# A change to a kernel

A Trainium2 kernel in raw Bass. Each change is traced through the code before it is run; then its result is given, and at the end why.

## The inputs

From the reference program:

~~~python
kernel_name = 'mk_gnn_preln_d1_gnn_r64_586c95'
~~~

The reference program's inputs, by name, type and shape:

~~~text
x: float32 [100000, 160]
src: int32 [25000]
dst: int32 [25000]
edge_attr_3: float32 [25000, 3]
edge_attr_64: float32 [25000, 64]
L0_gnn_W_skip0: float32 [64, 96]
L0_gnn_W_skip1: float32 [32, 32]
L0_gnn_W_nl0: float32 [64, 64]
L0_gnn_W_nl1: float32 [32, 32]
L0_gnn_W_fc1: float32 [64, 64]
L0_gnn_W_fc2: float32 [64, 224]
L0_gnn_W_out_s: float32 [96, 96]
L0_gnn_W_out_v: float32 [128, 32]
~~~

## The kernel

This version passes the check below. Parts that the changes do not touch are left out, as marked.

~~~python
from contextlib import ExitStack
import concourse.bass as bass
from concourse import mybir
ALU = mybir.AluOpType
ACT = mybir.ActivationFunctionType
F32 = mybir.dt.float32
F16 = mybir.dt.float16
BF16 = mybir.dt.bfloat16
I32 = mybir.dt.int32
AX_X = mybir.AxisListType.X
P = 128
EPS = 1e-5
def gnn_layer(nc, x, src, dst, edge_vec, edge_feat_t, w_skip0, w_skip1, w_nl0, w_nl1,
              w_fc1, w_fc2, w_out_s, w_out_v, out):
    N, F = x.shape
    S = w_skip0.shape[0]
    V = w_skip1.shape[0]
    SG = w_skip0.shape[1]
    W = w_fc2.shape[1]
    Z = SG + 3 * V
    assert (S, V, F, SG, W) == (64, 32, 160, 96, 224)
    ET, NT = src.shape
    GE = 4
    NG = NT // GE
    EF = w_fc1.shape[0]
    assert NT % GE == 0
    G = 8
    MN = P * G
    NM = -(-N // MN)
    LAST_P = (N - (NM - 1) * MN) // G
    assert N % G == 0
    BPM = G // 2
    NB = NM * BPM
    CAP = P // 2
    BR, BLOCK, BATCH = 20, 10, 5
    W_EVEN, W_ODD, SHARE, ROUND = 2.0 ** 4, 2.0 ** -12, 2.0 ** 16, 1.5 * 2.0 ** 23
    assert NT % BR == 0 and BR == 2 * BLOCK and BLOCK * ET < 2048 and ET * NT < 2 ** 15
    MW = 200
    LOCAL, NODE = Z, Z + 1
    TU = SG + 6 * V
    TS = 256
    messages = nc.dram_tensor("messages", (1 + ET * NT, MW), F32).ap()
    with ExitStack() as ctx:
        def sb(name, shape, dt=F32):
            return ctx.enter_context(nc.sbuf_tensor(name, shape, dt))
        def sem(name):
            return ctx.enter_context(nc.semaphore(name))
        ident = sb("ident", [P, P])
        tri_before = sb("tri_before", [ET, ET], F16)
        tri_rest = sb("tri_rest", [ET, ET], F16)
# ... lines 51 to 89 left out
        most_i = sb("most_i", [ET, 1], I32)
        wsk_a = sb("wsk_a", [P, SG + 2 * V])
        wsk_z = sb("wsk_z", [P, 4 * V])
        wnl_a = sb("wnl_a", [P, S + 2 * V])
        wnl_z = sb("wnl_z", [P, 4 * V])
        wfc1 = sb("wfc1", [2 * EF, 2 * EF])
        wfc2 = sb("wfc2", [2 * EF, W])
        wo_s = sb("wo_s", [S + V, SG])
        wo_v = sb("wo_v", [P, 2 * V])
        wo_u = sb("wo_u", [P, 2 * V])
# ... lines 100 to 102 left out
        both = sb("both", [ET, 2, BATCH])
# ... lines 104 to 108 left out
        D = 4
# ... lines 110 to 113 left out
        U, XU = 4, 8
        LV = 16
        SEED = 1597463007.0
        xb = sb("xb", [P, XU, G, F])
        n_stat = sb("n_stat", [P, 2, U * G, 6])
        n_sum = sb("n_sum", [P, 2, 5, U * G])
        n_seed = sb("n_seed", [P, 2, U * G], I32)
        n_step = sb("n_step", [P, 2, 2, U * G])
        n_rstd = sb("n_rstd", [P, 2, U * G])
        n_bias = sb("n_bias", [P, 2, U * G])
        nn = sb("nn", [P, 2, 2, F, 4])
        with ExitStack() as msg_ctx:
            def sb_msg(name, shape, dt=F32):
                return msg_ctx.enter_context(nc.sbuf_tensor(name, shape, dt))
            dst_g = sb_msg("dst_g", [P, D, GE], I32)
            xg = sb_msg("xg", [P, D, GE, F])
            ef = sb_msg("ef", [2 * EF, 2, 2 * ET])
            e_stat = sb_msg("e_stat", [ET, D, GE, 6])
            e_sum = sb_msg("e_sum", [ET, D, 5, GE])
            e_rstd = sb_msg("e_rstd", [ET, D, GE])
            e_bias = sb_msg("e_bias", [ET, D, GE])
            hn = sb_msg("hn", [ET, 2, F, GE])
            ht = sb_msg("ht", [P, 2, GE * ET])
            hz = sb_msg("hz", [P, 2, ET])
            hid = sb_msg("hid", [2 * EF, 2 * ET])
            w_sb = sb_msg("w_sb", [ET, 2, GE, W])
            tp = sb_msg("tp", [ET, 2, GE, 2 * TU])
            xvh = sb_msg("xvh", [ET, GE, 3, V])
            dot = sb_msg("dot", [ET, 2, GE, V])
            w4xv = sb_msg("w4xv", [ET, GE, 3, V])
            cr_a = sb_msg("cr_a", [ET, GE, 3, V])
            cr_b = sb_msg("cr_b", [ET, GE, 3, V])
            tpt = sb_msg("tpt", [P, 2, 3 * ET])
        RC = 10
        NC = NT // RC
        CREDIT = 2 * RC
        again = sb("again", [ET, 2, RC, MW])
        rel = sb("rel", [ET, 2, RC])
        macro_base = sb("macro_base", [ET, 1])
        iota_key = sb("iota_key", [ET, MN])
        key_hot = sb("key_hot", [ET, 2, MN])
        slot_m = sb("slot_m", [P, U, BPM], I32)
        mg = sb("mg", [P, U, BPM, MW])
        hot = sb("hot", [P, 2, BPM, P])
        nt_a = sb("nt_a", [P, 2, 4 * P])
        nt_z = sb("nt_z", [P, 2, P])
        sg = sb("sg", [P, 2, 4, V])
        ob = sb("ob", [P, U, G, F])
        s_in = sem("s_in")
        s_pad = sem("s_pad")
        s_w = sem("s_w")
        s_clr = sem("s_clr")
        s_const = sem("s_const")
        s_gp_steps = sem("s_gp_steps")
        s_dve_steps = sem("s_dve_steps")
        s_tab = sem("s_tab")
        s_sqrt = sem("s_sqrt")
        s_wready = sem("s_wready")
        s_row0 = sem("s_row0")
        s_held = sem("s_held")
        b_hot = sem("b_hot")
        b_pre = sem("b_pre")
        b_rank = sem("b_rank")
        b_off = sem("b_off")
        b_slot = sem("b_slot")
        b_split = sem("b_split")
        b_share = sem("b_share")
        b_dec = sem("b_dec")
        b_empty = sem("b_empty")
        b_const = sem("b_const")
        b_tab = sem("b_tab")
        b_rows_sb = sem("b_rows_sb")
        b_most = sem("b_most")
        b_fin = sem("b_fin")
        b_free = sem("b_free")
        b_last = sem("b_last")
        b_table = sem("b_table")
        e_idx = sem("e_idx")
        e_x = [sem(f"e_x{b}") for b in range(D)]
        e_f = [sem("e_f0"), sem("e_f1")]
        e_dot = sem("e_dot")
        e_cross = sem("e_cross")
        e_hu = sem("e_hu")
        e_fix = sem("e_fix")
        e_sums = sem("e_sums")
        e_var = sem("e_var")
        e_pw = sem("e_pw")
        e_ln = sem("e_ln")
        e_norm = sem("e_norm")
        e_t = sem("e_t")
        e_ht = sem("e_ht")
        e_h1 = sem("e_h1")
        e_hid = sem("e_hid")
        e_w = sem("e_w")
        e_wsb = sem("e_wsb")
        e_xs = sem("e_xs")
        e_px = sem("e_px")
        e_w4xv = sem("e_w4xv")
        e_gp = sem("e_gp")
        e_tp = sem("e_tp")
        e_tt = sem("e_tt")
        e_ttsb = sem("e_ttsb")
        e_m = sem("e_m")
        e_msb = sem("e_msb")
        e_st = [sem("e_st0"), sem("e_st1")]
        class Nodes:
            def __init__(self, name):
                self.x = [sem(f"{name}_x{u}") for u in range(XU)]
                self.idx = sem(f"{name}_idx")
                self.g = [sem(f"{name}_g{u}") for u in range(U)]
                self.root = sem(f"{name}_root")
                self.ln = sem(f"{name}_ln")
                self.norm = sem(f"{name}_norm")
                self.norm_d = sem(f"{name}_norm_d")
                self.t = sem(f"{name}_t")
                self.ht = sem(f"{name}_ht")
                self.hot = sem(f"{name}_hot")
                self.z = sem(f"{name}_z")
                self.sg = sem(f"{name}_sg")
                self.fs = sem(f"{name}_fs")
                self.mul = sem(f"{name}_mul")
                self.res = sem(f"{name}_res")
                self.st = [sem(f"{name}_st{u}") for u in range(U)]
        FIRST, SECOND, OPEN, ROUNDS = "first", "second", "open", "rounds"
        main = Nodes("n")
        redo = Nodes("r")
        r_iota = sem("r_iota")
        r_key = sem("r_key")
        r_m = [sem("r_m0"), sem("r_m1")]
        r_rel = sem("r_rel")
        r_base = sem("r_base")
        r_used = sem("r_used")
        weight_loads = [(wfc2[0:EF, :], w_fc2), (wfc2[EF:2 * EF, :], w_fc2)]
        for j in range(2):
            part = slice(EF * j, EF * j + EF)
            weight_loads.append((wfc1[part, part], w_fc1))
        weight_loads += [(wo_s[:, :], w_out_s), (wo_u[S:2 * S, V:2 * V], w_out_v[0:S, :]),
                         (wo_u[0:2 * V, 0:V], w_out_v[S:S + 2 * V, :]),
                         (wsk_a[0:S, 0:SG], w_skip0), (wnl_a[0:S, 0:S], w_nl0)]
        for j in range(2):
            weight_loads.append((wo_v[2 * V * j:2 * V * j + 2 * V, V * j:V * j + V], w_out_v[S:S + 2 * V, :]))
            rows = slice(S + V * j, S + V * j + V)
            weight_loads += [(wsk_a[rows, SG + V * j:SG + V * j + V], w_skip1),
                             (wnl_a[rows, S + V * j:S + V * j + V], w_nl1)]
        for j in range(4):
            cols = slice(V * j, V * j + V)
            weight_loads += [(wsk_z[j:P:4, cols], w_skip1), (wnl_z[j:P:4, cols], w_nl1)]
        def wait(eng, s, value):
            if not (isinstance(value, int) and value <= 0):
                eng.wait_ge(s, value)
        def earlier(q, b, depth, per):
            return q // depth * per if isinstance(q, int) else (q - b) * (per // depth)
        def edge_tiles(eng, body):
            def round_b(q):
                for k in range(BR):
                    body(q * BR + k, k, q)
            round_b(0)
            with eng.Fori(1, NT // BR - 1) as q:
                round_b(q)
            round_b(NT // BR - 1)
        def tile_exists(t):
            return not isinstance(t, int) or 0 <= t < NT
        def groups(eng, body):
            loops = (NG - 3 - D) // D
            for q in range(D):
                body(q, q % D)
            with eng.Fori(0, loops) as r:
                for b in range(D):
                    body(D * r + (D + b), b)
            for q in range(D * (loops + 1), NG + 3):
                body(q, q % D)
        def within(q):
            return not isinstance(q, int) or 0 <= q < NG
        def chunks(eng, body):
            with eng.Fori(0, NC // 2) as r:
                body(2 * r, 0)
                body(2 * r + 1, 1)
        def macros(eng, body):
            full = (NM - 4 - XU) // XU
            for i in range(XU):
                body(i, i % XU)
            with eng.Fori(0, full) as r:
                for u in range(XU):
                    body(XU * r + (XU + u), u)
            for i in range(XU + XU * full, NM):
                body(i, i % XU)
        def macro_exists(i):
            return not isinstance(i, int) or 0 <= i < NM
        with ExitStack() as psum_ctx:
            def ps(name, shape, dt=F32):
                return psum_ctx.enter_context(nc.psum_tensor(name, shape, dt))
            bank = [ps(f"bank{i}", [P, 1024]) for i in range(4)]
            p_cnt = [bank[0][0:ET, 512 * j:512 * j + NB] for j in range(2)]
            p_tab = [bank[1][:, 0:NB], bank[2][:, 0:NB]]
            p_t = bank[0][:, 0:GE * ET]
            p_h = p_t[:, 0:2 * ET]
            p_tz = bank[0][:, 512:512 + ET]
            p_w = bank[1][0:ET, :].rearrange("p (t c) -> p t c", c=TS)[:, :, 0:W]
            p_x = bank[2][0:ET, :].rearrange("p (t c) -> p t c", c=TS)[:, :, 0:F]
            p_xs = p_x[:, :, 0:S]
            p_xv = p_x[:, :, S:F].rearrange("p t (i k) -> p t i k", i=3)
            p_m = bank[3][0:ET, 0:2 * (V + Z)].rearrange("p (t c) -> p t c", c=V + Z)
            p_tt = bank[3][:, 512:512 + 3 * ET]
            q_t = [bank[0][:, 0:512], bank[0][:, 512:1024]]
            q_tz = [bank[1][:, 0:P], bank[1][:, 512:512 + P]]
            q_z = [bank[2 + h][:, :].rearrange("p (t c) -> p t c", c=TS) for h in range(2)]
            block = psum_ctx.enter_context(nc.Block())
            @block.sync
            def _(sp):
                sp.dma_start(src_i[:], src).then_inc(s_in, 16)
                sp.dma_start(vec[:], edge_vec).then_inc(s_in, 16)
                sp.wait_ge(s_pad, 1)
                sp.dma_start(dst_i[0:ET, :], dst).then_inc(s_in, 16)
                sp.wait_ge(s_clr, 1)
                for to, of in weight_loads:
                    sp.dma_start(to, of).then_inc(s_w, 16)
                sp.dma_start(messages[0:1, :], row0[:, :]).then_inc(s_row0, 16)
                def store_msgs(p, b):
                    sp.wait_ge(e_fix, p + 1)
                    rows = messages[bass.ds(p * (GE * ET) + 1, GE * ET), :]
                    sp.dma_start(rows.rearrange("(t p) c -> p t c", p=ET), msg[:, b, :, 0:MW]).then_inc(e_st[b], 16)
                def load_f(q, c):
                    wait(sp, e_h1, q - 1)
                    sp.dma_start(ef[:, c, :], edge_feat_t[bass.ds(q * (2 * EF), 2 * EF), :]).then_inc(e_f[c], 16)
                load_f(0, 0)
                def round_e(q, b):
                    if within(q + 1):
                        load_f(q + 1, 1 - b % 2)
                    if within(q - 3):
                        store_msgs(q - 3, 1 - b % 2)
                def nodes(n, every, parts=(FIRST, SECOND, OPEN, ROUNDS)):
                    def load_x(i, u):
                        rows = x[bass.ds(i * MN, MN), :].rearrange("(p g) f -> p g f", g=G)
                        sp.dma_start(xb[:, u, :, :], rows).then_inc(n.x[u], 16)
                    def load_last(u):
                        rows = x[(NM - 1) * MN:N, :].rearrange("(p g) f -> p g f", g=G)
                        sp.dma_start(xb[0:LAST_P, u, :, :], rows).then_inc(n.x[u], 16)
                    def store_o(i, u):
                        sp.wait_ge(n.res, i + 1)
                        if isinstance(i, int) and i == NM - 1:
                            rows = out[(NM - 1) * MN:N, :].rearrange("(p g) f -> p g f", g=G)
                            sp.dma_start(rows, ob[0:LAST_P, u % U, :, :]).then_inc(n.st[u % U], 16)
                        else:
                            rows = out[bass.ds(i * MN, MN), :].rearrange("(p g) f -> p g f", g=G)
                            sp.dma_start(rows, ob[:, u % U, :, :]).then_inc(n.st[u % U], 16)
                    if OPEN in parts:
                        for i in range(XU):
                            load_x(i, i)
                    if ROUNDS not in parts:
                        return
                    def round_n(i, u):
                        if macro_exists(i - 1):
# ... lines 366 to 368 left out
                        elif macro_exists(i + 7) and macro_exists(i - 1):
                            load_x(i + 7, (u + 7) % XU)
                        if every:
                            def chunk(k, b):
                                sp.wait_ge(r_used, RC * (i * NC + k - 1) + CREDIT)
                                rows = messages[bass.ds(k * (RC * ET) + 1, RC * ET), :]
                                sp.dma_start(again[:, b, :, :], rows.rearrange("(t p) c -> p t c", p=ET)
                                             ).then_inc(r_m[b], 16)
# ... lines 377 to 379 left out
                    for u in range(U):
                        sp.wait_ge(n.st[u], 16 * len(range(u, NM, U)))
                nodes(main, False, (OPEN,))
                groups(sp, round_e)
                nodes(main, False, (ROUNDS,))
                sp.wait_ge(b_fin, 1)
                with sp.If(sp.value_load(most_i[0:1, 0:1]) > CAP):
                    nodes(redo, True)
            @block.gpsimd
            def _(pool):
                pool.memset(dst_i[:], 0).then_inc(s_pad, 1)
                pool.memset(neg_half[:], -0.5).then_inc(s_const, 1)
                pool.memset(ident[:], 0.0).then_inc(s_gp_steps, 1)
                pool.memset(tri_before[:], 0.0).then_inc(s_gp_steps, 1)
                pool.memset(tri_rest[:], 0.0).then_inc(s_gp_steps, 1)
# ... lines 395 to 397 left out
                pool.wait_ge(s_gp_steps, 3)
                pool.affine_select(out=ident[:], in_=ident[:], compare_op=ALU.not_equal, fill=1.0, base=0,
                                   pattern=[[-1, P]], channel_multiplier=1).then_inc(s_const, 1)
                pool.affine_select(out=tri_before[:], in_=tri_before[:], compare_op=ALU.is_ge, fill=1.0, base=0,
# ... lines 402 to 404 left out
                def gathers(q, b):
                    wait(pool, e_norm, q - D + 1)
                    pool.wait_ge(e_idx, q + 1)
                    pool.sem_inc(s_held, 1)
                    for t in range(GE):
                        pool.indirect_dma_start(xg[:, b, t, :], None, x[:, :],
                                                bass.IndirectOffsetOnAxis(ap=dst_g[:, b, t:t + 1], axis=0)
                                                ).then_inc(e_x[b], 16)
                def scales(q, b):
                    pool.wait_ge(e_var, q + 1)
                    pool.tensor_tensor(e_rstd[:, b, :], e_sum[:, b, 4, :], neg_half[0:ET, 0:GE], ALU.pow).then_inc(e_pw, 1)
# ... lines 416 to 450 left out
                def round_e(q, b):
# ... lines 452 to 455 left out
                    if within(q - 1):
# ... lines 457 to 462 left out
                        pool.tensor_tensor(cr_a[:, :, 2, :], w4xv[:, :, 0, :],
                                           h[:, :, 1:2].to_broadcast((ET, GE, V)), ALU.mult).then_inc(e_gp, 1)
                def nodes(n, every):
                    def fetch(i, u):
                        m = u % U
                        wait(pool, n.z, 2 * (i - U) + 2)
                        pool.wait_ge(n.idx, i + 1)
                        pool.sem_inc(s_held, 1)
                        for k in range(BPM):
                            pool.indirect_dma_start(mg[:, m, k, :], None, messages[:, :],
                                                    bass.IndirectOffsetOnAxis(ap=slot_m[:, m, k:k + 1], axis=0)
                                                    ).then_inc(n.g[m], 16)
                    if not every:
                        fetch(0, 0)
                        fetch(1, 1)
                    def round_n(i, u):
                        if macro_exists(i + 2) and not every:
                            fetch(i + 2, (u + 2) % XU)
                    macros(pool, round_n)
# ... lines 482 to 485 left out
                pool.wait_ge(e_st[1], 16 * (NG // 2))
                nodes(main, False)
                pool.wait_ge(b_fin, 1)
                with pool.If(pool.value_load(most_i[0:1, 0:1]) > CAP):
                    pool.iota(iota_i[:], pattern=[[1, 4], [G, P]], base=0, channel_multiplier=0).then_inc(r_iota, 1)
                    nodes(redo, True)
            @block.vector
            def _(dve):
                steps = [0]
                def link(ins):
                    steps[0] += 1
                    ins.then_inc(s_dve_steps, 1)
                    dve.wait_ge(s_dve_steps, steps[0])
                for t in (wfc1, wo_v, wo_u, wsk_a, wsk_z, wnl_a, wnl_z, row0, zeros_w):
                    last = dve.memset(t[:], 0.0)
                link(last)
# ... lines 502 to 506 left out
                def rows_of(q, b):
                    wait(dve, e_x[b], earlier(q, b, D, 64))
                    dve.tensor_copy(dst_g[:, b, :], dst_i[:, bass.ds(q * GE, GE)]).then_inc(e_idx, 1)
# ... lines 510 to 537 left out
                def shift(bias, sums, rstd):
                    return dve.scalar_tensor_tensor(out=bias, in0=sums[:, 2, :], scalar=-0.5, in1=rstd,
                                                    op0=ALU.mult, op1=ALU.mult)
                def shift_e(q, b):
                    dve.wait_ge(e_pw, q + 1)
                    shift(e_bias[:, b, :], e_sum[:, b, :, :], e_rstd[:, b, :]).then_inc(e_ln, 1)
                def stats_e(q, b):
                    dve.wait_ge(e_x[b], earlier(q, b, D, 64) + 64)
                    wait(dve, e_norm, q - D + 1)
                    layer_norm(xg[0:ET, b, :, :], e_stat[:, b, :, :], e_sum[:, b, :, :], e_sums, 3 * q, e_var)
                dve.memset(empty[:, 0, :], 0.0)
                link(dve.memset(empty[:, 1, :], 0.5))
                def bins_of(t, k):
                    wait(dve, b_tab, t - BR + 1)
                    dve.tensor_scalar(bin_hot[:, k, :], iota_bin[0:ET, :], bin_of[:, bass.ds(t, 1)],
                                      weight[:, bass.ds(t, 1)], ALU.is_equal, ALU.mult).then_inc(b_hot, 1)
# ... lines 554 to 608 left out
                for j in range(2):
                    same, cross = slice(2 * V * j, 2 * V * j + V), slice(2 * V * j + V, 2 * V * j + 2 * V)
                    dve.tensor_scalar(wo_v[same, :], wo_v[same, :], 1.0 / 64.0, None, ALU.mult)
                    last = dve.tensor_scalar(wo_v[cross, :], wo_v[cross, :], 1.5 ** 0.5 / 64.0, None, ALU.mult)
                dve.tensor_scalar(wsk_a[:, SG:F], wsk_a[:, SG:F], 0.5, None, ALU.mult)
                last = dve.tensor_scalar(wsk_z[:], wsk_z[:], 0.5, None, ALU.mult)
                last.then_inc(s_wready, 1)
                dve.wait_ge(b_tab, NT)
# ... lines 617 to 645 left out
                def products(p, c):
# ... lines 647 to 656 left out
                    dve.tensor_tensor(xvh[:], h3.to_broadcast((ET, GE, 3, V)), p_xv, ALU.mult).then_inc(e_dot, 1)
                    parts = tp[:, c, :, SG:SG + 6 * V].rearrange("p t (i k) -> p t i k", i=3)
                    dve.tensor_tensor(tp[:, c, :, :].rearrange("p t (j k) -> p t j k", j=2)[:, :, :, 0:S],
                                      w[:, :, 0:2 * S].rearrange("p t (j k) -> p t j k", j=2),
# ... lines 661 to 679 left out
                def complete(p, c):
                    h3 = hat[:, bass.ds(p * GE, GE), 0:3].unsqueeze(3).to_broadcast((ET, GE, 3, V))
                    v = msg[:, c, :, SG:Z].rearrange("p t (i k) -> p t i k", i=3)
                    dve.wait_ge(e_msb, 2 * p + 2)
                    wait(dve, e_fix, p)
                    dve.tensor_tensor(hu[:], msg[:, c, :, Z:Z + V].unsqueeze(2).to_broadcast((ET, GE, 3, V)), h3,
                                      ALU.mult).then_inc(e_hu, 1)
                    dve.wait_ge(e_hu, p + 1)
                    dve.tensor_tensor(v, v, hu[:], ALU.add)
                    dve.tensor_copy(msg[:, c, :, LOCAL:NODE + 1], place_of[:, bass.ds(p * GE, GE), :]).then_inc(e_fix, 1)
                def round_e(q, b):
# ... lines 691 to 702 left out
                    if isinstance(q, int) and q == NG:
                        nodes(main, False, (FIRST,))
                    if isinstance(q, int) and q == NG + 2:
                        nodes(main, False, (SECOND, OPEN))
                def nodes(n, every, parts=(FIRST, SECOND, OPEN, ROUNDS)):
                    def stats_n(i, u, first=0, last=G):
                        if first == 0:
                            dve.wait_ge(n.x[u], earlier(i, u, XU, 16) + 16)
                        for g in range(first, last):
                            done = dve.bn_stats(n_stat[:, u // U, u % U * G + g, :], xb[:, u, g, :])
                        if last == G and (u % U == U - 1 or isinstance(i, int) and i == NM - 1):
                            done.then_inc(n.root, 1)
                    def level(i, u):
                        return (i - u) * (LV // U) + u // U * LV
                    def spread(i, u):
                        b, base = u // U, level(i, u)
                        stat, sums = n_stat[:, b, :, :], n_sum[:, b, :, :]
                        dve.wait_ge(n.root, base + 1)
                        dve.tensor_tensor(sums[:, 0, :], stat[:, :, 1], stat[:, :, 4], ALU.subtract)
                        dve.tensor_tensor(sums[:, 1, :], stat[:, :, 2], stat[:, :, 5], ALU.add)
                        dve.tensor_tensor(sums[:, 2, :], stat[:, :, 1], stat[:, :, 4], ALU.add).then_inc(n.root, 1)
                    def squares(i, u):
                        b, base = u // U, level(i, u)
                        sums = n_sum[:, b, :, :]
                        dve.wait_ge(n.root, base + 2)
                        dve.tensor_tensor(sums[:, 3, :], sums[:, 0, :], sums[:, 0, :], ALU.mult)
                        dve.tensor_scalar(sums[:, 1, :], sums[:, 1, :], 1.0 / F, EPS, ALU.mult, ALU.add).then_inc(n.root, 1)
                    def variance(i, u):
                        b, base = u // U, level(i, u)
                        sums = n_sum[:, b, :, :]
                        dve.wait_ge(n.root, base + 3)
                        dve.scalar_tensor_tensor(out=sums[:, 4, :], in0=sums[:, 3, :], scalar=0.25, in1=sums[:, 1, :],
                                                 op0=ALU.mult, op1=ALU.add).then_inc(n.root, 1)
                    def halve(i, u):
                        b, base = u // U, level(i, u)
                        dve.wait_ge(n.root, base + 4)
                        dve.tensor_scalar(n_seed[:, b, :], n_sum[:, b, 4, :].bitcast(I32), 1, None,
                                          ALU.logical_shift_right).then_inc(n.root, 1)
                    def seed(i, u):
                        b, base = u // U, level(i, u)
                        wait(dve, n.norm, 2 * (i - U))
                        dve.wait_ge(n.root, base + 5)
                        dve.tensor_scalar(n_rstd[:, b, :].bitcast(I32), n_seed[:, b, :], -1.0, SEED, ALU.mult,
                                          ALU.add).then_inc(n.root, 2)
                    def root_a(i, u, k):
                        b, base = u // U, level(i, u) + 3 * k
                        y = n_rstd[:, b, :]
                        dve.wait_ge(n.root, base + 7)
                        dve.tensor_tensor(n_step[:, b, 0, :], y, y, ALU.mult).then_inc(n.root, 1)
                    def root_b(i, u, k):
                        b, base = u // U, level(i, u) + 3 * k
                        dve.wait_ge(n.root, base + 8)
                        dve.scalar_tensor_tensor(out=n_step[:, b, 1, :], in0=n_step[:, b, 0, :], scalar=-0.5,
                                                 in1=n_sum[:, b, 4, :], op0=ALU.mult, op1=ALU.mult).then_inc(n.root, 1)
                    def root_c(i, u, k):
                        b, base = u // U, level(i, u) + 3 * k
                        y = n_rstd[:, b, :]
                        dve.wait_ge(n.root, base + 9)
                        dve.scalar_tensor_tensor(out=y, in0=n_step[:, b, 1, :], scalar=1.5, in1=y,
                                                 op0=ALU.add, op1=ALU.mult).then_inc(n.root, 1)
                    def shift_n(i, u):
                        b, base = u // U, level(i, u)
                        dve.wait_ge(n.root, base + 16)
                        shift(n_bias[:, b, :], n_sum[:, b, :, :], n_rstd[:, b, :]).then_inc(n.ln, U)
                    def hot_n(i, u, half):
                        m = u % U
                        if half == 0:
                            dve.wait_ge(n.g[m], earlier(i, m, U, 64) + 64)
                            wait(dve, n.z, 2 * (i - 2) + 2)
                        bins = slice(2 * half, 2 * half + 2)
                        made = dve.tensor_tensor(hot[:, u % 2, bins, :], iota_local[:].unsqueeze(1).to_broadcast((P, 2, P)),
                                                 mg[:, m, bins, LOCAL:LOCAL + 1].to_broadcast((P, 2, P)), ALU.is_equal)
                        if half == 1:
                            made.then_inc(n.hot, 1)
                    def gate(i, u, h):
                        if h == 0:
                            wait(dve, n.st[u % U], earlier(i, u % U, U, 16))
                        dve.wait_ge(n.sg, 2 * i + h + 1)
                        z = q_z[h]
                        o = ob[:, u % U, 4 * h:4 * h + 4, :]
                        dve.wait_ge(n.fs, 2 * i + h + 1)
                        for j in range(3):
                            part = slice(SG + V * j, SG + V * j + V)
                            last = dve.scalar_tensor_tensor(out=o[:, :, S + V * j:S + V * j + V], in0=sg[:, h, :, :], scalar=1.0,
                                                            in1=z[:, :, part], op0=ALU.add, op1=ALU.mult)
                        last.then_inc(n.mul, 1)
                    def residual(i, u):
                        dve.wait_ge(n.mul, 2 * i + 2)
                        o = ob[:, u % U, :, :]
                        dve.tensor_tensor(o, o, xb[:, u, :, :], ALU.add).then_inc(n.res, 1)
                    def places(i):
                        def chunk(k, b):
                            c = i * NC + k
                            dve.wait_ge(r_m[b], (c + (2 if b == 0 else 1)) // 2 * 16 if isinstance(c, int)
                                        else (c + (2 if b == 0 else 1)) * 8)
                            dve.tensor_scalar(rel[:, b, :], again[:, b, :, NODE], macro_base[:, :], None,
                                              ALU.subtract).then_inc(r_rel, 1)
                            dve.wait_ge(r_rel, c + 1)
                            for t in range(RC):
                                m = c * RC + t
                                dve.wait_ge(r_used, m - 1 + CREDIT)
                                dve.tensor_scalar(key_hot[:, t % 2, :], iota_key[:], rel[:, b, t:t + 1], None,
                                                  ALU.is_equal).then_inc(n.hot, 1)
# ... lines 806 to 808 left out
                    def norm_last(i, u):
                        wait(dve, n.t, 2 * (i - 2) + 1)
                        dve.wait_ge(n.ln, i - u % U + U)
                        c = u % U * G + 3
                        dve.tensor_scalar(nn[:, u % 2, 0, :, 3], xb[:, u, 3, :], n_rstd[:, u // U, c:c + 1],
                                          n_bias[:, u // U, c:c + 1], ALU.mult, ALU.add).then_inc(n.norm_d, 1)
                    if FIRST in parts:
# ... lines 816 to 842 left out
                    if ROUNDS not in parts:
                        return
                    if not every:
                        hot_n(0, 0, 0)
                        hot_n(0, 0, 1)
                    def round_n(i, u):
# ... lines 849 to 863 left out
                        if extract:
                            variance(j, w)
                        if macro_exists(i + 1) and not every:
                            hot_n(i + 1, after, 0)
                            if extract:
# ... lines 869 to 899 left out
                        elif measure:
                            stats_n(s, v)
                        if every:
                            places(i)
                        gate(i, u, 0)
# ... lines 905 to 909 left out
                groups(dve, round_e)
                nodes(main, False, (ROUNDS,))
                dve.wait_ge(b_fin, 1)
                with dve.If(dve.value_load(most_i[0:1, 0:1]) > CAP):
# ... lines 914 to 917 left out
                    dve.wait_ge(r_key, 1)
                    nodes(redo, True)
            @block.scalar
            def _(act):
                act.wait_ge(s_tab, 1)
                act.activation(vec_r[:], vec_d2[:], ACT.Sqrt).then_inc(s_sqrt, 1)
                def norm_e(q, b, tiles):
                    act.wait_ge(e_ln, q + 1)
                    wait(act, e_t, q - 1)
                    for t in tiles:
                        last = act.activation(hn[:, b % 2, :, t], xg[0:ET, b, t, :], ACT.Relu,
                                              bias=e_bias[:, b, t:t + 1], scale=e_rstd[:, b, t:t + 1])
                    if GE - 1 in tiles:
                        last.then_inc(e_norm, 1)
                act.wait_ge(b_const, 1)
                def tile_b(t, k, q):
                    if k % BATCH < BATCH - 1:
# ... lines 935 to 940 left out
                        r = k % BLOCK
                        act.activation(slot_v[:, r, :], off_slot[:, s, :], ACT.Relu, bias=row_no[:, r:r + 1],
                                       scale=neg_row[:, r:r + 1]).then_inc(b_slot, 1)
                    if isinstance(t, int) and t == BR - 1:
# ... lines 945 to 950 left out
                def round_e(q, b):
                    c = b % 2
                    def take(t):
                        p = q - 2
                        if within(p):
                            act.wait_ge(e_tt, GE * p + t + 1)
                            wait(act, e_m, GE * p + t - 1)
                            act.activation(tpt[:, t % 2, :], p_tt, ACT.Copy).then_inc(e_ttsb, 1)
                    def put(p, c, j):
                        if within(p):
                            act.wait_ge(e_m, GE * p + 2 * j + 2)
                            if j == 0:
                                wait(act, e_st[c], earlier(p, c, 2, 16))
                            act.activation(msg[:, c, 2 * j:2 * j + 2, :], p_m, ACT.Copy).then_inc(e_msb, 1)
                    if within(q):
                        act.wait_ge(e_t, q + 1)
                        wait(act, e_xs, q - 1)
                        act.activation(ht[:, c, :], p_t, ACT.Copy)
                        act.activation(hz[:, c, :], p_tz, ACT.Copy).then_inc(e_ht, 1)
                    put(q - 3, 1 - c, 1)
                    take(0)
                    if within(q):
                        act.wait_ge(e_h1, q + 1)
                        wait(act, e_w, q)
                        act.activation(hid[:], p_h, ACT.Relu).then_inc(e_hid, 1)
                    take(1)
                    if within(q + 1):
                        norm_e(q + 1, (b + 1) % D, range(0, 2))
                    take(2)
                    put(q - 2, c, 0)
                    if within(q + 1):
                        norm_e(q + 1, (b + 1) % D, range(2, 4))
                    take(3)
                    if within(q):
                        act.wait_ge(e_w, q + 1)
                        wait(act, e_tp, q - 1)
                        act.activation(w_sb[:, c, :, :], p_w, ACT.Copy).then_inc(e_wsb, 1)
                    if isinstance(q, int) and q == NG + 2:
                        nodes(main, False, (OPEN,))
                def nodes(n, every, parts=(FIRST, SECOND, OPEN, ROUNDS)):
                    def norm(i, u, h):
                        act.wait_ge(n.ln, i - u % U + U)
                        wait(act, n.t, 2 * (i - 2) + h + 1)
                        for g in range(4 * h, 4 * h + 3 + h):
                            c = u % U * G + g
                            last = act.activation(nn[:, u % 2, h, :, g % 4], xb[:, u, g, :], ACT.Relu,
                                                  bias=n_bias[:, u // U, c:c + 1], scale=n_rstd[:, u // U, c:c + 1])
                        last.then_inc(n.norm, 1)
                    def evacuate(i, h):
                        act.wait_ge(n.t, 2 * i + h + 1)
                        wait(act, n.z, 2 * i + h - 1)
                        act.activation(nt_a[:, h, :], q_t[h], ACT.Relu)
                        act.activation(nt_z[:, h, :], q_tz[h], ACT.Relu).then_inc(n.ht, 1)
                    def gates(i, u, h):
                        if h == 0:
                            wait(act, n.st[u % U], earlier(i, u % U, U, 16))
                        act.wait_ge(n.z, 2 * i + h + 1)
                        wait(act, n.mul, 2 * i + h - 1)
                        act.activation(sg[:, h, :, :], q_z[h][:, :, S:SG], ACT.Tanh, scale=0.5).then_inc(n.sg, 1)
                        act.activation(ob[:, u % U, 4 * h:4 * h + 4, 0:S], q_z[h][:, :, 0:S], ACT.Silu).then_inc(n.fs, 1)
                    def rows_of(i, u):
                        m = u % U
                        wait(act, n.g[m], earlier(i, m, U, 64))
                        act.activation(slot_m[:, m, :], slots_i[:, bass.ds(i * BPM, BPM)], ACT.Copy).then_inc(n.idx, 1)
                    if OPEN in parts:
                        norm(0, 0, 0)
                        norm(0, 0, 1)
                        if not every:
                            act.wait_ge(b_fin, 1)
                            for i in range(U):
                                rows_of(i, i)
                    if ROUNDS not in parts:
                        return
                    evacuate(0, 0)
                    def round_n(i, u):
                        if macro_exists(i - 1):
                            gates(i - 1, (u + 7) % XU, 1)
                        evacuate(i, 1)
                        if macro_exists(i + 1):
                            norm(i + 1, (u + 1) % XU, 0)
                        gates(i, u, 0)
                        if macro_exists(i + 1):
                            evacuate(i + 1, 0)
                            norm(i + 1, (u + 1) % XU, 1)
                        if macro_exists(i + 4) and not every:
                            rows_of(i + 4, (u + 4) % XU)
                    macros(act, round_n)
                    gates(NM - 1, (NM - 1) % XU, 1)
                groups(act, round_e)
                nodes(main, False, (ROUNDS,))
                act.wait_ge(b_fin, 1)
                with act.If(act.value_load(most_i[0:1, 0:1]) > CAP):
                    nodes(redo, True)
            @block.tensor
            def _(pe):
                pe.wait_ge(b_hot, 1)
                for o in (*p_cnt, *p_tab):
                    pe.matmul(o, zeros_h[0:ET, 0:o.shape[0]], zeros_h[0:ET, :], start=True, stop=False,
                              skip_group_check=True)
                def count(k, tri, of, stop=False):
                    return pe.matmul(p_cnt[k % 2], tri[:], bin_hot[:, of % BR, :], start=False, stop=stop,
                                     skip_group_check=True)
                def table(t, k, q):
                    if k % BLOCK == 0:
                        wait(pe, b_empty, 2 * q + k // BLOCK - 1)
                    if k % BATCH == BATCH - 1:
                        pe.wait_ge(b_last, BR // BATCH * q + k // BATCH + 1)
                    else:
                        pe.wait_ge(b_slot, (BR - BR // BATCH) * q + k - k // BATCH + 1)
                    closing = isinstance(t, int) and t >= NT - 2 * BLOCK and k % BLOCK == BLOCK - 1
                    pe.matmul(p_tab[k // BLOCK % 2], slot_v[:, k % BLOCK, :], bin_hot[:, k, :], start=False, stop=closing,
                              skip_group_check=True).then_inc(b_tab, 1)
                count(0, tri_before, 0).then_inc(b_pre, 1)
                pe.wait_ge(b_hot, 2)
                count(1, ones_h, 0)
                count(1, tri_before, 1).then_inc(b_pre, 1)
                def tile_b(t, k, q):
                    if tile_exists(t + 2):
                        pe.wait_ge(b_hot, t + 3)
                    pe.wait_ge(b_rank, t + 1)
                    count(k, tri_rest, k, not tile_exists(t + 2))
                    if tile_exists(t + 2):
                        count(k, ones_h, k + 1)
                        count(k, tri_before, k + 2).then_inc(b_pre, 1)
                    if tile_exists(t - BLOCK):
                        table(t - BLOCK, (k - BLOCK) % BR, q if k >= BLOCK else q - 1)
# ... lines 1077 to 1080 left out
                pe.wait_ge(s_w, 16 * len(weight_loads))
                idt = ident[0:ET, 0:ET]
                TURN = (0, SG, SG + P)
                def turn_rows(q, c):
                    pe.wait_ge(e_norm, q + 1)
                    wait(pe, e_ht, q)
                    wait(pe, e_hid, q)
                    for t in range(GE):
                        pe.transpose(p_t[:, t * ET:(t + 1) * ET], hn[:, c, 0:P, t], idt)
                    pe.transpose(p_tz, hn[:, c, P:F, :], idt).then_inc(e_t, 1)
                turn_rows(0, 0)
                def round_e(q, b):
                    p, c = q - 2, b % 2
                    def turn(t, p=p, c=c):
                        if not within(p):
                            return
                        if t == 0:
                            pe.wait_ge(e_tp, p + 1)
                        wait(pe, e_ttsb, GE * p + t)
                        for i in range(3):
                            last = pe.transpose(p_tt[:, i * ET:(i + 1) * ET], tp[:, c, t, TURN[i]:TURN[i] + P], idt)
                        last.then_inc(e_tt, 1)
                    def project(t):
                        if not within(p):
                            return
                        pe.wait_ge(e_ttsb, GE * p + t + 1)
                        if isinstance(p, int) and p + t == 0:
# ... lines 1108 to 1110 left out
                        a = tpt[:, t % 2, :]
                        pe.matmul(p_m[:, t % 2, 0:SG], a[0:SG, 0:ET], wo_s[:], start=(t % 2 == 0), stop=True,
                                  skip_group_check=True)
                        pe.matmul(p_m[:, t % 2, SG:SG + 2 * V], a[:, ET:2 * ET], wo_v[:], start=False, stop=True,
                                  skip_group_check=True)
                        last = pe.matmul(p_m[:, t % 2, SG + 2 * V:Z + V], a[:, 2 * ET:3 * ET], wo_u[:],
                                         start=False, stop=True, skip_group_check=True)
                        last.then_inc(e_m, 1)
                    def weights(tiles):
                        if not within(q):
                            return
                        if 0 in tiles:
                            pe.wait_ge(e_hid, q + 1)
                            wait(pe, e_wsb, q)
                        for t in tiles:
                            part = slice(EF * (t // 2), EF * (t // 2) + EF)
                            last = pe.matmul(p_w[:, t, :], hid[part, t % 2 * ET:(t % 2 + 1) * ET], wfc2[part, :],
                                             start=True, stop=True)
                        if GE - 1 in tiles:
                            last.then_inc(e_w, 1)
                    if within(q):
                        pe.wait_ge(e_f[c], earlier(q, c, 2, 16) + 16)
                        pe.wait_ge(e_ht, q + 1)
                        pe.matmul(p_h, wfc1[:], ef[:, c, :], start=True, stop=True).then_inc(e_h1, 1)
                    turn(1)
                    project(0)
                    weights((0, 2))
                    turn(2)
                    project(1)
                    weights((1, 3))
                    turn(3)
                    project(2)
                    if within(q + 1):
                        turn_rows(q + 1, 1 - c)
                    project(3)
                    turn(0, p + 1, 1 - c)
                    if within(q):
                        wait(pe, e_px, q)
                        for t in range(GE):
                            pe.matmul(p_x[:, t, 0:P], ht[:, c, t * ET:(t + 1) * ET], wnl_a[:],
                                      start=(t % 2 == 0), stop=True, skip_group_check=True)
                            if t % 2 == 1:
                                j = t // 2
                                last = pe.matmul(p_x[:, 2 * j:2 * j + 2, P:F], hz[:, c, :],
                                                 wnl_z[:, 2 * V * j:2 * V * j + 2 * V],
                                                 start=False, stop=True, skip_group_check=True)
                        last.then_inc(e_xs, 1)
                groups(pe, round_e)
                pe.wait_ge(e_msb, 2 * NG)
                def nodes(n, every):
                    def turn(i, u, h):
                        pe.wait_ge(n.norm, 2 * i + h + 1)
                        if h == 0:
                            pe.wait_ge(n.norm_d, i + 1)
                        wait(pe, n.ht, 2 * i + h - 1)
                        for t in range(4):
                            pe.transpose(q_t[h][:, t * P:(t + 1) * P], nn[:, u % 2, h, 0:P, t], ident[:])
                        pe.transpose(q_tz[h], nn[:, u % 2, h, P:F, :], ident[:]).then_inc(n.t, 1)
                    def skip(i, h):
                        z = q_z[h]
                        pe.wait_ge(n.ht, 2 * i + h + 1)
                        wait(pe, n.mul, 2 * i + h - 1)
                        for t in range(4):
                            pe.matmul(z[:, t, 0:F], nt_a[:, h, t * P:(t + 1) * P], wsk_a[:], start=(t % 2 == 0),
                                      stop=False, skip_group_check=True)
                            if t % 2 == 1:
                                j = t // 2
                                pe.matmul(z[:, 2 * j:2 * j + 2, F:Z], nt_z[:, h, :],
                                          wsk_z[:, 2 * V * j:2 * V * j + 2 * V],
                                          start=False, stop=every, skip_group_check=True)
                    def add(i, u, h):
                        pe.wait_ge(n.hot, i + 1)
                        for t in (0, 2, 1, 3):
                            slots = slice(CAP * (t // 2), CAP * (t // 2) + CAP)
                            pair = 2 * h + t % 2
                            last = pe.matmul(q_z[h][:, t, 0:Z], hot[slots, u % 2, pair, :], mg[slots, u % U, pair, 0:Z],
                                             start=False, stop=True, skip_group_check=True)
                        last.then_inc(n.z, 1)
                    def add_every(i):
                        def chunk(k, b):
                            for t in range(RC):
                                pe.wait_ge(n.hot, (i * NC + k) * RC + t + 1)
                                for g in range(G):
                                    last = pe.matmul(q_z[g // 4][:, g % 4, 0:Z], key_hot[:, t % 2, g * P:g * P + P],
                                                     again[:, b, t, 0:Z], start=False, stop=True, skip_group_check=True)
                                last.then_inc(r_used, 1)
                        chunks(pe, chunk)
                        for h in range(2):
                            pe.matmul(q_z[h][:, 0, 0:Z], zeros_w[:], again[:, 0, 0, 0:Z], start=False, stop=True,
                                      skip_group_check=True).then_inc(n.z, 1)
                    turn(0, 0, 0)
                    def round_n(i, u):
                        turn(i, u, 1)
                        skip(i, 0)
                        if not every:
                            add(i, u, 0)
                        if macro_exists(i + 1):
                            turn(i + 1, (u + 1) % XU, 0)
                        skip(i, 1)
                        if every:
                            add_every(i)
                        else:
                            add(i, u, 1)
                    macros(pe, round_n)
                nodes(main, False)
                pe.wait_ge(b_fin, 1)
                with pe.If(pe.value_load(most_i[0:1, 0:1]) > CAP):
                    pe.sem_inc(r_used, CREDIT)
                    nodes(redo, True)
_WEIGHTS = ["W_skip0", "W_skip1", "W_nl0", "W_nl1", "W_fc1", "W_fc2", "W_out_s", "W_out_v"]
def _swap(a, rows, cols):
    import numpy as _np
    n = a.shape[0]
    v = a[:, 64:].reshape(n, rows, cols).transpose(0, 2, 1).reshape(n, rows * cols)
    return _np.ascontiguousarray(_np.concatenate([a[:, :64], v], axis=1))
def layout(inputs):
    import numpy as _np
# ... lines 1228 to 1237 left out
    for name in _WEIGHTS:
        arrays[name] = _np.ascontiguousarray(_np.asarray(inputs[f"L0_gnn_{name}"]))
    return arrays
def kernel(**inputs):
    import concourse.bacc as _bacc
    from concourse import mybir as _mybir
    from concourse.bass_utils import run_bass_kernel_spmd as _run
    arrays = layout(inputs)
    nc = _bacc.Bacc("TRN2", target_bir_lowering=False, num_devices=1)
    args = [nc.dram_tensor(n, a.shape, _mybir.dt.from_np(a.dtype), kind="ExternalInput").ap()
            for n, a in arrays.items()]
    out = nc.dram_tensor("out_0_dram", arrays["x"].shape, _mybir.dt.float32, kind="ExternalOutput").ap()
    gnn_layer(nc, *args, out)
    r = _run(nc, [arrays], core_ids=[0])
    return _swap(r.results[0]["out_0_dram"], 3, 32)
~~~

## The check

Each version is built for the chip and then run in the instruction-level simulator with its race detector on. The run must end, and the outputs must be finite and agree with the reference within bounds. A version can fail by a data race, a semaphore race, a deadlock, NaN or inf, wrong values, a read of memory that it has not written, or a refusal by the build. The simulator fills memory that was never written with NaN and refuses most reads of bytes that still belong to an earlier tile.

## Change 1, to the kernel above

~~~diff
--- before.py
+++ after.py
@@ -155,8 +155,7 @@
         slot_m = sb("slot_m", [P, U, BPM], I32)
         mg = sb("mg", [P, U, BPM, MW])
         hot = sb("hot", [P, 2, BPM, P])
-        nt_a = sb("nt_a", [P, 2, 4 * P])
-        nt_z = sb("nt_z", [P, 2, P])
+        nt = sb("nt", [P, 2, 5 * P])
         sg = sb("sg", [P, 2, 4, V])
         ob = sb("ob", [P, U, G, F])
         s_in = sem("s_in")
@@ -314,8 +313,7 @@
             p_xv = p_x[:, :, S:F].rearrange("p t (i k) -> p t i k", i=3)
             p_m = bank[3][0:ET, 0:2 * (V + Z)].rearrange("p (t c) -> p t c", c=V + Z)
             p_tt = bank[3][:, 512:512 + 3 * ET]
-            q_t = [bank[0][:, 0:512], bank[0][:, 512:1024]]
-            q_tz = [bank[1][:, 0:P], bank[1][:, 512:512 + P]]
+            q_t = [bank[h][:, 0:5 * P] for h in range(2)]
             q_z = [bank[2 + h][:, :].rearrange("p (t c) -> p t c", c=TS) for h in range(2)]
             block = psum_ctx.enter_context(nc.Block())
             @block.sync
@@ -999,8 +997,7 @@
                     def evacuate(i, h):
                         act.wait_ge(n.t, 2 * i + h + 1)
                         wait(act, n.z, 2 * i + h - 1)
-                        act.activation(nt_a[:, h, :], q_t[h], ACT.Relu)
-                        act.activation(nt_z[:, h, :], q_tz[h], ACT.Relu).then_inc(n.ht, 1)
+                        act.activation(nt[:, h, :], q_t[h], ACT.Relu).then_inc(n.ht, 1)
                     def gates(i, u, h):
                         if h == 0:
                             wait(act, n.st[u % U], earlier(i, u % U, U, 16))
@@ -1165,19 +1162,21 @@
                         wait(pe, n.ht, 2 * i + h - 1)
                         for t in range(4):
                             pe.transpose(q_t[h][:, t * P:(t + 1) * P], nn[:, u % 2, h, 0:P, t], ident[:])
-                        pe.transpose(q_tz[h], nn[:, u % 2, h, P:F, :], ident[:]).then_inc(n.t, 1)
+                        pe.transpose(q_t[h][:, 4 * P:5 * P], nn[:, u % 2, h, P:F, :], ident[:]).then_inc(n.t, 1)
                     def skip(i, h):
                         z = q_z[h]
                         pe.wait_ge(n.ht, 2 * i + h + 1)
                         wait(pe, n.mul, 2 * i + h - 1)
-                        for t in range(4):
-                            pe.matmul(z[:, t, 0:F], nt_a[:, h, t * P:(t + 1) * P], wsk_a[:], start=(t % 2 == 0),
-                                      stop=False, skip_group_check=True)
-                            if t % 2 == 1:
-                                j = t // 2
-                                pe.matmul(z[:, 2 * j:2 * j + 2, F:Z], nt_z[:, h, :],
-                                          wsk_z[:, 2 * V * j:2 * V * j + 2 * V],
-                                          start=False, stop=every, skip_group_check=True)
+                        for j in range(2):
+                            pe.matmul(z[:, 2 * j:2 * j + 2, F:Z], nt[:, h, 4 * P:5 * P],
+                                      wsk_z[:, 2 * V * j:2 * V * j + 2 * V], start=True, stop=False,
+                                      skip_group_check=True)
+                        for t in (0, 1, 2, 3):
+                            o = (t + 2) % 4
+                            pe.matmul(z[:, t, 0:SG], nt[0:S, h, t * P:(t + 1) * P], wsk_a[0:S, 0:SG],
+                                      start=False, stop=every, skip_group_check=True)
+                            pe.matmul(z[:, o, SG:F], nt[S:P, h, o * P:(o + 1) * P], wsk_a[S:P, SG:F],
+                                      start=False, stop=every, skip_group_check=True)
                     def add(i, u, h):
                         pe.wait_ge(n.hot, i + 1)
                         for t in (0, 2, 1, 3):
~~~

### Trace

1. The hunks, in order.
- Hunk 1: SBUF `nt_a` [P,2,512] and `nt_z` [P,2,128] become `nt` [P,2,640]. The bytes are the same.
- Hunk 2: `q_t[h]` becomes `bank[h][:, 0:640]`, and `q_tz` goes. Each `bank[i]` is [128,1024] fp32, two 2 KiB banks, called iL (columns 0:512) and iH (512:1024) below.
- Hunk 3: `evacuate` makes one Relu over 640 PSUM columns into `nt[:, h, :]`, carrying `n.ht`.
- Hunk 4a: the fifth transpose of `turn` writes `q_t[h][:, 512:640]`, carrying `n.t`.
- Hunk 4b: `skip` is reordered. Two `start=True` matmuls on `F:Z` come first. Then, per t, a K=64 matmul on partitions 0:64 writes `z[:, t, 0:96]` and a K=64 matmul on partitions 64:128 writes `z[:, o, 96:160]`.

2. Hunks 1 and 3, `nt`. The writer is `evacuate(i, h)` and the reader is `skip(i, h)`, after `pe.wait_ge(n.ht, 2*i+h+1)`. `n.ht` still rises once per call: 1 after (0,0), 2 after (0,1), 2i+h+1 in general. All 640 columns are written before the first read. Can the rewrite overtake the earlier reader? `wait(act, n.z, 2*i+h-1)` at (1,0) needs 1, which is the last matmul of `add(0,0)`, issued after `skip(0,0)`. Matmuls complete in program order per the Trainium skill, "TensorE: Matmul & The Clock Gate", so that wait closes it. The activation reads 0L and part of 0H in one instruction; trn2 allows one instruction to read several PSUM banks.

3. Hunks 2 and 4a, banks. Now h=0 uses 0L and 0H, and h=1 uses 1L and 1H. Each transpose output stays inside one bank: columns 0:128 up to 384:512 in L, and 512:640 in H. TensorE writes h=1 while ScalarE reads h=0, on disjoint banks. The rewrite of `q_t[h]` waits on `wait(pe, n.ht, 2*i+h-1)`: `turn(1,0)` needs 1, the single Relu of (0,0), which now covers both regions.

4. Handover from the edge phase. `turn(0,0,0)` follows `pe.wait_ge(e_msb, 2 * NG)`. `p_t` and `p_tz` (0L, 0H) and `p_w` (1L, 1H) are read by ScalarE in `round_e` of q ≤ NG-1. The final `put(q - 3, 1 - c, 1)` falls in round NG+2, later on ScalarE's strict FIFO queue. The set of four banks that the node phase writes is 0L, 0H, 1L, 1H before and after; the new columns 128:512 of 1L belong to `p_w`, whose last copy precedes that `put`. VectorE's `products` is partly left out; its printed PSUM read is `p_xv` in `bank[2]`.

5. Hunk 4b, layout. Z = 96+96 = 192, TS = 256. In `q_z[h]`, t=0,1 lie in the L bank (offsets 0, 256) and t=2,3 in the H bank. The j=0 matmul writes [128,2,32] at columns 160:192 and 416:448 of L; j=1 does the same in H. The moving operand is 64 columns, matching 2×32.

6. Accumulation bits. The Trainium skill, "PSUM — Partial Sum Buffer", states that a `first_mm` matmul clears the written-bits of its whole bank on the quadrants it writes, and later matmuls without it overwrite where bits are clear. Each bank gets exactly one `start=True` per `skip`, as its first write, with M=128. The eight following matmuls hit disjoint fresh columns: 0:96 and 96:160 for each of t=0..3, since o runs 2,3,0,1. Every column 0:192 of every t is thus written once, and `add` or `add_every` accumulates on set bits.

7. Values. Before, `nt_a[0:128]` times `wsk_a[0:128, 0:160]`. `wsk_a` is zeroed and loaded at `[0:S, 0:SG]`, `[64:96, 96:128]` and `[96:128, 128:160]`. It is block diagonal, so columns 0:96 depend on rows 0:64 only and columns 96:160 on rows 64:128 only. The split drops only zero blocks, and the 0.5 scale on `wsk_a[:, SG:F]` stays in effect. Both operands of each matmul start on the same partition (0 or 64), a legal tile position; the output starts at partition 0.

8. Row tiles. The same PSUM page warns that different row tiles may not write one bank at the same time, with an error or wrong sums as the measured result. Call A the row tile at partition 0 and B the one at 64. The issue order is:
- A→L (t=0), B→H (o=2)
- A→L (t=1), B→H (o=3)
- A→H (t=2), B→L (o=0)
- A→H (t=3), B→L (o=1)
Within each trip the pair uses different banks. Across trips: B→H then A→L is disjoint, and B→H (o=2) is followed one trip later only by A→L and B→H, the same tile.

9. The crossing between t=1 and t=2. `z[:, o, SG:F]` with o=3 comes from rows 64:128 and writes bank H. The next instruction, `z[:, t, 0:SG]` with t=2, comes from rows 0:64 and also writes bank H, all four quadrants. No `then_inc`, wait or full-height matmul stands between them. Matmuls on different row groups overlap, starting a few nanoseconds apart; ordered starts and ends do not make the writes disjoint in time. The columns differ (768+96.. against 512..), but a different address in one bank × quadrant still collides. Likewise B→L (o=0) stands two places behind A→L (t=1), separated only by matmuls on H. This holds in `skip(0,0)`, in a middle macro and in `skip(NM-1,1)` alike.

10. Does the passing `add` contradict step 9? Its order (0,2,1,3) gives rows 0:64→L, rows 64:128→H, rows 0:64→L, rows 64:128→H. Each bank there is written by one row tile only, so it never has this pairing. Its entry is now different: `skip` ends with A→H, B→L, and `add` begins with A→L after `pe.wait_ge(n.hot, i + 1)`. That wait is on VectorE's `hot_n` and says nothing about completion of the B→L matmul. Formerly a K=128 matmul ended `skip`. This is a second adjacent pair from different row tiles on one bank.

11. Waits and counts. No wait was removed; `n.t`, `n.ht` and `n.z` rise once per call as before, so no semaphore race or hang arises. `stop=every` has no hardware effect.

12. Weighing. Shapes, space, accumulation bits, values and cross-engine ordering close in steps 2 to 7 and 11. The unordered same-bank writes from two row tiles remain, first met in `skip(0, 0)` on the H bank of `bank[2]`, between o=3 and t=2, then on the L bank at o=0 and again at the entry of `add(0,0,0)`. They are in the instruction stream on every schedule. Whether the builder refuses the pattern beforehand, or the simulator overlooks it, the Trainium skill does not say. The forecast is a PSUM bank conflict, reported as a data race.

Verdict before the run: it fails with a data race (chance of passing: 25 in 100).

### Result

The version failed with a data race.

~~~text
PsumBankConflict: PSUM bank conflict (core 0): PE WRITE(bank2) and the earlier PE WRITE(bank2) both use PSUM bank 5, partitions 0-31, and nothing orders them: the earlier instruction is PE instruction #2819 and engine PE is only synchronized with PE instructions through #2808. PSUM collision: two Tensor Engine matmuls from different row tiles (stationary operands at SBUF partitions 64 and 0, tiling mode 64x128) write the same PSUM bank quadrant (partitions 0-127 and 0-127) without ordering. The PE array runs different row tiles of one tiling mode concurrently; on trn2 this is NRT error 1004 (PSUM_COLLISION) at 4 or more fp32 columns per matmul and silently wrong sums at 1-2 columns.
Prior Instruction I-13725 :  PE Matmult out=[dt.float32@bank2_set+864:[[1024, 128], [1, 64]]] in=[dt.float32@wsk_a_set+10336:[[160, 64], [1, 64]], dt.float32@nt_set+82304:[[1280, 64], [1, 128]]] start_tensor_calc=False stop_tensor_calc=False tile_size=(64, 128) tile_position=(64, 0) 
Current Instruction I-13726 :  PE Matmult out=[dt.float32@bank2_set+512:[[1024, 128], [1, 96]]] in=[dt.float32@wsk_a_set:[[160, 64], [1, 96]], dt.float32@nt_set+256:[[1280, 64], [1, 128]]] start_tensor_calc=False stop_tensor_calc=False tile_size=(64, 128) tile_position=(0, 0) 
~~~

## Trying a fix

Step 9 found this: I-13725 is o=3 (offset 864, rows 64), I-13726 is t=2 (offset 512, rows 0), unordered in `bank2`. Step 10's `add` entry is the same slip. One PE wait between halves, reordered so the second half matches `add`, orders both.

~~~diff
--- before.py
+++ after.py
@@ -229,4 +229,5 @@
                 self.hot = sem(f"{name}_hot")
                 self.z = sem(f"{name}_z")
+                self.half = sem(f"{name}_half")
                 self.sg = sem(f"{name}_sg")
                 self.fs = sem(f"{name}_fs")
@@ -1172,10 +1173,14 @@
                                       wsk_z[:, 2 * V * j:2 * V * j + 2 * V], start=True, stop=False,
                                       skip_group_check=True)
-                        for t in (0, 1, 2, 3):
+                        for t in (2, 3, 0, 1):
+                            if t == 0:
+                                pe.wait_ge(n.half, 2 * i + h + 1)
                             o = (t + 2) % 4
                             pe.matmul(z[:, t, 0:SG], nt[0:S, h, t * P:(t + 1) * P], wsk_a[0:S, 0:SG],
                                       start=False, stop=every, skip_group_check=True)
-                            pe.matmul(z[:, o, SG:F], nt[S:P, h, o * P:(o + 1) * P], wsk_a[S:P, SG:F],
-                                      start=False, stop=every, skip_group_check=True)
+                            last = pe.matmul(z[:, o, SG:F], nt[S:P, h, o * P:(o + 1) * P], wsk_a[S:P, SG:F],
+                                             start=False, stop=every, skip_group_check=True)
+                            if t == 3:
+                                last.then_inc(n.half, 1)
                     def add(i, u, h):
                         pe.wait_ge(n.hot, i + 1)
~~~

The first half writes row tile 0 to H and 64 to L; its completion is awaited before the tiles swap banks. `add` keeps that swapped assignment, so its entry is safe. `n.half` reaches 2*i+h+1 once per `skip`, and its increment precedes the wait, so no deadlock follows. Column coverage is unchanged. The risks are two more semaphores and a conflict at the full-height boundaries, which the original ordering of modes makes unlikely. Chance of passing: 87 in 100.

The patched version passed the check.

The run confirms that one PE wait per `skip`, with the trips taken as `(2, 3, 0, 1)`, removes the reported conflict and leaves none that the check reports; the patched version was not run on a chip. It cures the fault. It gives up overlap between the halves, and keeps the single Relu and the row split. The new trip order was not tested apart from the wait, so its need at `add`'s entry is argued, not proven.

## Why change 1 failed

The rule comes from the Trainium skill, "PSUM — Partial Sum Buffer": different row tiles must not write one bank unsynchronised. By that page a chip is harmed too, with error 1004 at these widths. Before the change, `skip` used full-height matmuls only, and `add` gave each bank to a single row tile, so no bank passed from one row tile to another.

The trace in hindsight. Steps 9 and 10 decided it. One count in step 9 is false: "stands two places behind A→L (t=1)"; it is three places, with two matmuls between. Step 4, "columns 128:512 of 1L belong to `p_w`", is false for 224:256 and 480:512, since `p_w` takes 224 of every 256 columns; that step also rested on the partly left-out `products`. Its "set of four banks that the node phase writes" is that of the transposes alone; `skip` and `add` write the four banks of `bank[2]` and `bank[3]`. Step 12's doubt is settled: the build accepted the pattern and the simulator caught it. The pair of step 10 was never reached in the failing run. The patched version keeps the 640-column Relu, which the simulator accepts.

To carry over. When a full-height matmul is split into row tiles, list tile and PSUM bank for each matmul in issue order, continuing into the next routine. Wherever a bank quadrant passes from one row tile to another of the same tiling mode, look for a TensorE wait that implies, directly or through other engines, that a matmul at or after the earlier tile's last write is complete, or for an explicit drain.
